# A change to a kernel

A Trainium2 kernel in raw Bass. Each change is traced through the code before it is run; then its result is given, and at the end why.

## The inputs

From the reference program:

~~~python
kernel_name = 'mk_conv_preact_d2_conv_nchw64_8ecc4f'
_drawn_inputs = setup_inputs
def setup_inputs(seed: int = 0):
    np.random.seed(seed)
    _w = jnp.asarray
    def _rec_inputs():
        import jax
        import jax.numpy as jnp
        _gk = jax.random.key(seed)
        x = -0.000125 + 0.9999 * jax.random.normal(jax.random.fold_in(_gk, 1), (8, 64, 256, 256), jnp.float32)
        return x
    x = _rec_inputs()
    def _L0_conv_setup():
        import jax, jax.numpy as jnp
        import numpy as np
        from jax import lax
        KERNEL = 3
        STRIDE = 1
        PADDING = 1
        DILATION = 1
        key = jax.random.key(seed)
        k1, k2, k3, k4, k5 = jax.random.split(key, 5)
        B, C, H, W = (8, 64, 256, 256)
        x = jax.random.normal(k1, (B, C, H, W), dtype=jnp.float32)
        depthwise_weights = jax.random.normal(k2, (C, 1, KERNEL, KERNEL), dtype=jnp.float32)
        pointwise_weights = jax.random.normal(k3, (C, C, 1, 1), dtype=jnp.float32)
        attention_weights = jax.random.normal(k4, (C, C), dtype=jnp.float32)
        global_attention_weight = jax.random.normal(k5, (C, C), dtype=jnp.float32)
        return {'x': x, 'depthwise_weights': depthwise_weights, 'pointwise_weights': pointwise_weights, 'attention_weights': attention_weights, 'global_attention_weight': global_attention_weight}
    _L0_conv_all = _L0_conv_setup()
    _L0_conv_in = {k: v for k, v in _L0_conv_all.items() if k in ('depthwise_weights', 'pointwise_weights', 'attention_weights', 'global_attention_weight', )}
    del _L0_conv_all
    def _L1_conv_setup():
        import jax, jax.numpy as jnp
        import numpy as np
        from jax import lax
        B, CIN, COUT, K, H, W = (32, 64, 64, 3, 160, 160)
        STRIDE, PAD = (1, 1)
        key = jax.random.key(seed)
        kx, kw = jax.random.split(key)
        x = jax.random.normal(kx, (B, CIN, H, W), dtype=jnp.float32)
        fan_in, fan_out = (CIN * K * K, COUT * K * K)
        std = float(np.sqrt(2.0 / (fan_in + fan_out)))
        w = jax.random.normal(kw, (COUT, CIN, K, K), dtype=jnp.float32) * std
        return {'x': x, 'w': w}
    _L1_conv_all = _L1_conv_setup()
    _L1_conv_in = {k: v for k, v in _L1_conv_all.items() if k in ('w', )}
    del _L1_conv_all
    return {
        "x": x,
        "L0_conv_depthwise_weights": _L0_conv_in["depthwise_weights"],
        "L0_conv_pointwise_weights": _L0_conv_in["pointwise_weights"],
        "L0_conv_attention_weights": _L0_conv_in["attention_weights"],
        "L0_conv_global_attention_weight": _L0_conv_in["global_attention_weight"],
        "L1_conv_w": _L1_conv_in["w"],
    }
def setup_inputs(seed=0):
    import zlib
    import numpy as np
    out = dict(_drawn_inputs(seed))
    spreads = {}
    factors = {}
    for name, (base, spread) in spreads.items():
        noise = np.random.default_rng([zlib.crc32(name.encode()), seed]).standard_normal(out[name].shape)
        drawn = base * np.exp(spread * noise) if base else spread * noise
        out[name] = jnp.asarray(drawn.astype(out[name].dtype))
    for name, factor in factors.items():
        out[name] = (out[name] * factor).astype(out[name].dtype)
    return out
~~~

## The kernel

This version passes the check below. Parts that the changes do not touch are left out, as marked.

~~~python
from contextlib import ExitStack
import concourse.bass as bass
import numpy as np
from concourse import mybir
F32 = mybir.dt.float32
F16 = mybir.dt.float16
I16 = mybir.dt.int16
I32 = mybir.dt.int32
ALU = mybir.AluOpType
ACT = mybir.ActivationFunctionType
AX = mybir.AxisListType
RMAX = bass.bass_isa.ReduceOp.max
ds = bass.ds
C = 64
G = 4
RING = 41
LAG = 3
BEFORE = 34
SLOTS = 13
PLACES = 16
PIECES = 16
EPS = 1e-5
PACK = 1536.0
MAGIC = 12582912.0
XSCALE = 64.0
WEXP = 2.0 ** 13
PSCALE = 2.0 ** 12
class Chunk:
    def __init__(self, n):
        self.i = n % 32
        self.par = n % 2
        self.q = n % 4
        self.z = n % 3
    def at(self, number):
        return self.i == number
def conv_preact(nc, x, att, gatt, pwT, dw, w1T, w1n, ident, same_group, members, out):
    NB, _, H, W = x.shape
    NP = H // 2
    NC = NP // G
    NH = NC // 2
    HW = W // 2
    PW = W + 2
    HPW = HW + 2
    CE = G * W
    NPIECE = NC // PIECES if NC % PIECES == 0 else 1
    NPIECES = NC // NPIECE
    assert NC == 32
    xv = x.rearrange("b c (s r) w -> b r c s w", r=2)
    ov = out.rearrange("b c (s r) w -> b r c s w", r=2)
    def place(img, i):
        return (img * NC + i) % RING * CE
    def taken(img, ch):
        at = place(img, ch.i)
        first = 0 if ch.at(0) else 1
        if ch.at(NC - 1):
            return [(at + W, 1, G - 1)]
        after = place(img, ch.i + 1)
        if after == at + CE:
            return [(at + first * W, first, G + 1 - first)]
        return [(at + first * W, first, G - first), (after, G, 1)]
    def kept(ch):
        if ch.at(0):
            return [(G * ch.z, 0, 1), (G * ch.z + 1, 1, G)]
        return [(G * ch.z + 1, 1, G - 1 if ch.at(NC - 1) else G)]
    def again(ch):
        return [(0, G, 1)] if ch.z == 2 and not ch.at(NC - 1) else []
    def packed(ch):
        if ch.at(0):
            return [(0, 0, 1), (1, 1, G)]
        if ch.q < 3:
            return [(G * ch.q + 1, 1, G)]
        return [(G * ch.q + 1, 1, G - 1)] + ([] if ch.at(NC - 1) else [(0, G, 1)])
    def shared(ch):
        return G - 1 if ch.at(NC - 1) else G
    def together(ch):
        return [(0, 0, G + 1)] if ch.at(0) else kept(ch) + again(ch)
    def swaps(ch):
        return ([(G * ch.z, 0, 1)] if ch.at(0) else []) + [(G * ch.z + 1, 1, shared(ch))] + again(ch)
    def xh_count(n):
        return 32 * sum(len(swaps(Chunk(m))) for m in range(n % 2, n + 1, 2) if m > 0)
    def buf(ch, j):
        return 2 * G - 1 if j == 0 else G * ch.par + j - 1
    ALL = NB * NC
    def parts_at(t):
        return range(NC, NC + 3) if t == 0 else range(t + BEFORE, t + BEFORE + 1)
    AGGR_STEP, SCALE_STEP = NC - 3, NC - 2
    with ExitStack() as ctx:
        def sb(name, shape, dt):
            return ctx.enter_context(nc.sbuf_tensor(name, shape, dt))
        def sem(name):
            return ctx.enter_context(nc.semaphore(name))
        psA = ctx.enter_context(nc.psum_tensor("psA", [128, 2, CE], F32))
        psB = ctx.enter_context(nc.psum_tensor("psB", [128, 2, CE // 2], F32))
        psL = ctx.enter_context(nc.psum_tensor("psL", [128, 2, CE // 2], F32))
        psP = psL[:, 1, :]
        ring = sb("ring", [128, RING * CE], F32)
        xc = sb("xc", [128, G + 1, W], F32)
        xn = sb("xn", [128, 2 * G, PW], F16)
        xh = sb("xh", [128, SLOTS, PW], F16)
        xl = sb("xl", [128, SLOTS, PW], F16)
        sg = sb("sg", [128, G + 1, PW], F16)
# ... lines 102 to 108 left out
        W1 = sb("W1", [128, 3, 3, C], F16)
        bnt = sb("bnt", [128, 2 * NC, 6], F32)
        colp = sb("colp", [128, 2, NC], F32)
        smalls = sb("smalls", [128, 90], F32)
        sums = smalls[:, 0:12].rearrange("p (a k) -> p a k", a=2)
# ... lines 114 to 116 left out
        small = smalls[0:C, 58:66].rearrange("p (a k) -> p a k", a=2)
        wst, aggr = smalls[:, 40:48], smalls[:, 48:50]
        aggr4 = smalls[:, 50:58].rearrange("p (a k) -> p a k", a=2)
        st4 = smalls[:, 58:66].rearrange("p (a k) -> p a k", a=2)
        st, columns = smalls[:, 66:78], smalls[:, 78:89]
        MG = sb("MG", [128, 128], F32)
# ... lines 123 to 134 left out
        MT = nflat[:, 3 * C:4 * C]
        U2, soft = (nflat[0:C, k * C:(k + 2) * C].rearrange("p (a c) -> p a c", a=2) for k in (4, 6))
        GG = nflat[0:C, 8 * C:10 * C]
        w1t = pk[:].rearrange("p s w -> p (s w)")[:, 0:2 * 9 * C].bitcast(F32).rearrange("p (t c) -> p t c", t=9)
        w1s = xflat[:, 768:1056].bitcast(F16).rearrange("p (t c) -> p t c", t=9)
        magic, spare, early, mean0, rstd0, border, nmean_even, nmean_odd, osc, wmean, shift0 = (
            columns[:, k:k + 1] for k in range(11))
# ... lines 142 to 149 left out
        stats_chain = sem("stats_chain")
# ... lines 151 to 164 left out
        gg_rdy = sem("gg_ready")
        bn_done = sem("bn_done")
        xc_rdy = sem("xc_ready")
        xn_rdy = sem("xhigh_plain_ready")
        xh_rdy = sem("xhigh_ready")
        xh_in = [sem("xhigh_swapped_even"), sem("xhigh_swapped_odd")]
        right_rdy = sem("right_signs_scaled")
        xh_first = sem("xhigh_first_ready")
        xl_rdy = sem("xlow_ready")
        a_mm = sem("a_products")
        a_post = sem("a_added")
        straight_left = sem("straight_left_bank")
        cross_left = sem("crossing_left_bank")
        sign_left = sem("crossing_left_signs")
        products_done = sem("products_done")
        sums_done = sem("shared_products_done")
        sh_rdy = sem("row_sums_high_ready")
        pf_rdy = sem("shared_result_ready")
        norm_rdy = sem("normalisation_ready")
        lo_rdy = sem("low_weights_ready")
        border_rdy = sem("border_ready")
        prep_done = sem("preparation_done")
        avg_rdy = sem("avg_ready")
        mean1_rdy = sem("mean1_ready")
        sg_rdy = sem("signs_ready")
        pk_rdy = sem("packed_ready")
        b_mm = sem("b_products")
        rnd_rdy = sem("rounded_ready")
        suma_rdy = sem("suma_ready")
        y_rdy = sem("y_ready")
        aggr_rdy = sem("aggr_ready")
        gath_rdy = sem("stats_gathered")
        var_rdy = sem("var_ready")
        sqrt_rdy = sem("sqrt_ready")
        LO, HI = (0, C), (C, 128)
        def ld_count(g):
            return (g - NC) // 2 + 1
        block = ctx.enter_context(nc.Block())
        @block.sync
        def _(sp):
            def load_chunk(g):
                img, i = divmod(g, NC)
                if g >= NC + 2:
                    sp.wait_ge(ld[g % 2], 32 * (ld_count(g) - 1))
                if g >= RING:
                    sp.wait_ge(stored[(g - RING) % 2], 32 * ((g - RING) // 2 + 1))
                elif g == RING - 1:
                    sp.wait_ge(prep_done, 1)
                    sp.wait_ge(w_rdy, 3)
                at = place(img, i)
                for r in range(2):
                    sp.dma_start(ring[64 * r:64 * r + 64, at:at + CE],
                                 xv[img, r, :, i * G:i * G + G, :]).then_inc(ld[g % 2], 16)
            def swap_high(n):
                ch = Chunk(n)
                sp.wait_ge(xn_rdy, n + 1)
                if n >= 2:
                    sp.wait_ge(products_done, n - 1)
                for (i0, i1), (o0, o1) in ((LO, HI), (HI, LO)):
                    for slot, j, rows in swaps(ch):
                        k = buf(ch, j)
                        sp.dma_start(xh[o0:o1, slot:slot + rows, :],
                                     xn[i0:i1, k:k + rows, :]).then_inc(xh_in[n % 2], 16)
            def store_chunk(g):
                img, i = divmod(g, NC)
                sp.wait_ge(y_rdy, g + 1)
                if g >= 2:
                    sp.wait_ge(stored[g % 2], 32 * (g // 2))
                at = place(img, i)
                for r in range(2):
                    sp.dma_start(ov[img, r, :, i * G:i * G + G, :],
                                 ring[64 * r:64 * r + 64, at:at + CE]).then_inc(stored[g % 2], 16)
            for p in range(NPIECES):
                lo, hi = p * NPIECE, (p + 1) * NPIECE
                sp.dma_start(ring[0:64, lo * CE:hi * CE], xv[0, 0, :, lo * G:hi * G, :]).then_inc(piece_in[p], 16)
            sp.wait_ge(piece_in[NPIECES - 3], 32)
            for g in range(NC, RING):
                load_chunk(g)
            for t in range(ALL):
                if t + 1 < ALL:
                    swap_high(t + 1)
                if RING <= t + RING - LAG - 3 < ALL:
                    load_chunk(t + RING - LAG - 3)
                if t > LAG:
                    store_chunk(t - LAG - 1)
            for g in range(ALL - LAG - 1, ALL):
                store_chunk(g)
            for g in (ALL - 2, ALL - 1):
                sp.wait_ge(stored[g % 2], 32 * (g // 2 + 1))
        @block.gpsimd
        def _(pool):
            for k, src in enumerate((att, gatt)):
                nc.gpsimd.dma_start(attx[:, k, :], src).then_inc(att_in, 16)
            for dst, src in ((pwt, pwT), (idt, ident), (grp[:], same_group), (member, members), (dwt[0:C], dw),
                             (dwt[C:128], dw)):
                nc.gpsimd.dma_start(dst, src).then_inc(w_in, 16)
            for edge in (0, PW - 1):
                nc.gpsimd.memset(xh[:, :, edge:edge + 1], 0.0).then_inc(pz, 1)
                nc.gpsimd.memset(xl[:, :, edge:edge + 1], 0.0).then_inc(pz, 1)
            nc.gpsimd.memset(magic[:], MAGIC).then_inc(pz, 1)
# ... lines 265 to 277 left out
            for edge in (0, PW - 1):
                nc.gpsimd.memset(sg[:, :, edge:edge + 1], 0.0).then_inc(pz, 1)
                nc.gpsimd.memset(xn[:, :, edge:edge + 1], 0.0).then_inc(pz, 1)
            def low_part(n):
                ch = Chunk(n)
                pool.wait_ge(xn_rdy, n + 1)
                for slot, j, rows in kept(ch) + again(ch):
                    k = buf(ch, j)
                    ins = nc.gpsimd.tensor_tensor(xl[:, slot:slot + rows, 1:W + 1], xc[:, j:j + rows],
                                                  xn[:, k:k + rows, 1:W + 1], ALU.subtract)
                ins.then_inc(xl_rdy, 1)
            def pack(n):
                pool.wait_ge(right_rdy, n + 1)
                for slot, j, rows in packed(Chunk(n)):
                    here = pk[:, slot:slot + rows]
                    ins = nc.gpsimd.tensor_tensor(here, here, sg[:, j:j + rows, 0:HPW], ALU.add)
                ins.then_inc(pk_rdy, 1)
# ... lines 295 to 303 left out
        def _(act):
            def load_pieces(first, end):
                for p in range(first, end):
                    lo, hi = p * NPIECE, (p + 1) * NPIECE
                    nc.scalar.dma_start(ring[64:128, lo * CE:hi * CE],
                                        xv[0, 1, :, lo * G:hi * G, :]).then_inc(piece_in[p], 16)
            load_pieces(0, 6)
            for k in range(2):
                act.wait_ge(chain, 4)
                nc.scalar.activation(expd[:, k, :], attx[:, k, :], ACT.Exp, bias=small[:, k, 1:2],
                                     accum_out=small[:, k, 2:3]).then_inc(exps, 1)
            load_pieces(6, 10)
            act.wait_ge(w1_in, 16 * 4)
            nc.scalar.activation(w1s, w1t, ACT.Sign).then_inc(w1sign, 1)
            act.wait_ge(exps, 2)
            nc.scalar.activation(early[0:C, :], small[:, 1, 2:3], ACT.Sqrt)
            act.wait_ge(w1sign, 1)
            for (p0, p1), rows in ((LO, (1, 0, 2)), (HI, (2, 1, 0))):
                for k, dy in enumerate(rows):
                    ins = nc.scalar.activation(W1[p0:p1, :, k, :], w1s[p0:p1, 3 * dy:3 * dy + 3, :], ACT.Copy)
            ins.then_inc(w_rdy, 1)
            load_pieces(10, 12)
            act.wait_ge(mt_rdy, 1)
            for (p0, p1), rows in ((LO, (2, 1, 0)), (HI, (0, 1, 2))):
                for k, dy in enumerate(rows):
                    for dx in range(3):
                        ins = nc.scalar.activation(W0f[p0:p1, dx, k, :], MT[p0:p1, :], ACT.Copy,
                                                   scale=dwt[p0:p1, 3 * dy + dx:3 * dy + dx + 1])
                if p0 == 0:
                    load_pieces(12, 14)
            ins.then_inc(w0_blocks, 1)
            act.wait_ge(w0_blocks, 1)
            nc.scalar.activation(W0t, W0f, ACT.Abs).then_inc(abs_rdy, 1)
            load_pieces(14, NPIECES)
            act.wait_ge(scale_rdy, 1)
            nc.scalar.activation(W0t, W0f, ACT.Copy, scale=wst[:, 5:6]).then_inc(w0_rdy, 1)
            nc.scalar.activation(W0h[:], W0f, ACT.Copy, scale=wst[:, 5:6]).then_inc(w0_rdy, 1)
            for p0, p1 in (LO, HI):
                ins = nc.scalar.activation(idw[p0:p1, :], idt, ACT.Copy, scale=PSCALE)
            ins.then_inc(w_rdy, 1)
            act.wait_ge(pz, 15)
            def high_part(n):
                ch = Chunk(n)
                act.wait_ge(xc_rdy, n + 1)
                if n == 0:
                    nc.scalar.activation(xh[C:128, 0:G + 1, 1:W + 1], xc[0:C], ACT.Copy).then_inc(xh_rdy, 1)
                    return
                if n >= 2:
                    act.wait_ge(products_done, n - 1)
                    act.wait_ge(xl_rdy, n - 1)
                    act.wait_ge(sh_rdy, n - 1)
                if n > 1 and ch.at(1):
                    act.wait_ge(xh_in[0], xh_count(n - 1))
                for slot, j, rows in kept(ch):
                    k = buf(ch, j)
                    ins = nc.scalar.activation(xn[:, k:k + rows, 1:W + 1], xc[:, j:j + rows], ACT.Copy)
                ins.then_inc(xn_rdy, 1)
            def signs(n):
                img, i = divmod(n, NC)
                ch = Chunk(n)
                if ch.at(0):
                    act.wait_ge(mean1_rdy, img + 1)
                act.wait_ge(a_post, n + 1 if ch.at(NC - 1) else n + 2)
                if n > 0:
                    act.wait_ge(pk_rdy, n)
                pieces = taken(img, ch)
                if ch.at(0):
# ... lines 371 to 376 left out
                if n >= 3:
                    act.wait_ge(b_mm, n - 2)
                act.wait_ge(sg_rdy, n + 1)
                for slot, j, rows in packed(ch):
                    ins = nc.scalar.activation(pk[:, slot:slot + rows], sg[:, j:j + rows, HW:PW], ACT.Copy,
                                               scale=PACK)
                ins.then_inc(right_rdy, 1)
            def keep_shared(n):
                act.wait_ge(sums_done, n + 1)
                if n > 0:
                    act.wait_ge(a_mm, n)
                at = 2 * n % 4 * W
                nc.scalar.activation(pf[:, at:at + 2 * W], psP, ACT.Copy, scale=1.0 / PSCALE).then_inc(pf_rdy, 1)
            def round_b(n):
                act.wait_ge(b_mm, n + 1)
                if n >= 1:
                    act.wait_ge(y_rdy, n)
                nc.scalar.activation(rnd[:], psB[:, n % 2], ACT.Identity, bias=magic[:, 0:1],
                                     scale=1.0 / PACK).then_inc(rnd_rdy, 1)
            def square_root(img):
                act.wait_ge(var_rdy, img + 1)
                nc.scalar.activation(st[:, 6:7], st[:, 5:6], ACT.Sqrt).then_inc(sqrt_rdy, 1)
            square_root(0)
# ... lines 400 to 415 left out
        def _(pe):
# ... lines 417 to 427 left out
            def mean_average(img):
                pe.wait_ge(border_rdy, img + 1)
                if img > 0:
                    pe.wait_ge(y_rdy, img * NC - LAG)
                pe.matmul(psL[:, 0, 8:9], MG[:], border, start=True, stop=True).then_inc(avg_rdy, 1)
            def gather_stats(img):
                if img > 0:
                    pe.wait_ge(y_rdy, (img - 1) * NC + SCALE_STEP - LAG - 1)
                pe.wait_ge(aggr_rdy, img + 1)
                pe.matmul(psL[:, 0, 0:8], grp[:], aggr4.rearrange("p a k -> p (a k)"), start=True,
                          stop=True).then_inc(gath_rdy, 1)
            def columns(ch, first, pairs, width):
                slot = G * ch.z + first
                return [(slot if slot >= 0 else SLOTS - 2, pairs, 0, pairs * width)]
            def sign_columns(ch, first):
                slot = (G * ch.q + first) % PLACES
                cut = min(G, PLACES - slot)
                out = [(slot, cut, 0, cut * HW)]
                if cut < G:
                    out.append((0, G - cut, cut * HW, G * HW))
                return out
            def above_of(ch, g):
                if ch.at(0) and g == 0:
                    return [(G * ch.z, 1, W, 2 * W)]
                return columns(ch, 2 * g - 1, 2, W)
            def below_of(ch, g):
                below = columns(ch, 2 * g + 1, 2, W)
                if ch.at(NC - 1) and g == 1:
                    return [(below[0][0], 1, 0, W)]
                return below
            def piece(out0, src0, bank, weights, src, places, width, start, stop):
                for k, (slot, rows, c0, c1) in enumerate(places):
                    mm = pe.matmul(bank[out0:out0 + C, c0:c1], weights[src0:src0 + C, :],
                                   src[src0:src0 + C, slot:slot + rows, width[0]:width[0] + width[1]],
                                   start=start and k == 0, stop=stop and k + 1 == len(places))
                return mm
            def pair(cross, bank, src, dx, width, low, high, start, stop):
                piece(0, C if cross else 0, bank, low[0], src, low[1], (dx, width), start, stop)
                return piece(C, 0 if cross else C, bank, high[0], src, high[1], (dx, width), start, stop)
            def bank_of(ch, g):
                return psA[:, ch.par, 2 * W * g:2 * W * g + 2 * W]
            def own_high(ch, g, dx, cross, start):
                wt, at = W0h[:, dx, 1 if cross else 0, :], columns(ch, 2 * g, 2, W)
                return pair(cross, bank_of(ch, g), xh, dx, W, (wt, at), (wt, at), start, False)
            def beside_high(ch, g, dx):
                wt = W0h[:, dx, 2, :]
                return pair(False, bank_of(ch, g), xh, dx, W, (wt, above_of(ch, g)), (wt, below_of(ch, g)), False, False)
            def own_rest(ch, g, dx):
                wt, at = W0l[:, dx, 0, :], columns(ch, 2 * g, 2, W)
                return pair(False, bank_of(ch, g), xh, dx, W, (wt, at), (wt, at), False, False)
            def beside_rest(ch, g, dx):
                wt = W0l[:, dx, 2, :]
                return pair(False, bank_of(ch, g), xh, dx, W, (wt, above_of(ch, g)), (wt, below_of(ch, g)), False, False)
            def own_rest_natural(ch, dx):
                wt, k = W0l[:, dx, 3, :], buf(ch, 2)
                return pair(True, bank_of(ch, 1), xn, dx, W, (wt, [(k, 2, 0, 2 * W)]), (wt, [(k, 2, 0, 2 * W)]),
                            False, False)
            def centre_low(ch, g, dx):
                wt, at = W0h[:, dx, 1, :], columns(ch, 2 * g, 2, W)
                return pair(False, bank_of(ch, g), xl, dx, W, (wt, at), (wt, at), False, False)
            def own_low(ch, g, dx):
                wt, at = W0h[:, dx, 2, :], columns(ch, 2 * g, 2, W)
                return pair(True, bank_of(ch, g), xl, dx, W, (wt, at), (wt, at), False, False)
            def beside_low(ch, g, dx):
                wt = W0h[:, dx, 0, :]
                return pair(True, bank_of(ch, g), xl, dx, W, (wt, above_of(ch, g)), (wt, below_of(ch, g)), False, False)
            def first_row(ch, dx, cross):
                wt, at = W0l[:, dx, 1, :], columns(ch, 0, 1, W)
                return pair(cross, bank_of(ch, 0), xh, dx, W, (wt, at), (wt, at), False, False)
            def shared_rows(ch, dx):
                for half, rows in ((0, (0, 3)), (1, (1, 2))):
                    count = 1 if half == 0 and ch.at(NC - 1) else 2
                    at, step = rows[0], rows[1] - rows[0]
                    k0 = C * (1 - half)
                    mm = pe.matmul(psP[C * half:C * half + C, 0:count * W], W0l[k0:k0 + C, dx, 1, :],
                                   sh[k0:k0 + C, at:at + step * (count - 1) + 1:step, dx:dx + W],
                                   start=dx == 0, stop=dx == 2)
                return mm
# ... lines 506 to 523 left out
            def sign_own(ch, dx, cross, start, stop=False):
                at = sign_columns(ch, 0)
                return pair(cross, psB[:, ch.par], pk, dx, HW, (W1[:, dx, 0, :], at), (W1[:, dx, 1, :], at),
                            start, stop)
            def sign_beside(ch, dx):
                above = sign_columns(ch, -1)
                if ch.at(0):
                    above = [(0, G - 1, HW, G * HW)]
                below = sign_columns(ch, 1)
                if ch.at(NC - 1):
                    below = [(below[0][0], G - 1, 0, (G - 1) * HW)]
                return pair(True, psB[:, ch.par], pk, dx, HW, (W1[:, dx, 2, :], above), (W1[:, dx, 2, :], below),
                            False, False)
            def straight_signs(u, j):
                if j == 0:
                    pe.wait_ge(sign_left, u + 1)
                mm = sign_own(Chunk(u), j, False, False, j == 2)
                if j == 2:
                    mm.then_inc(b_mm, 1)
            def crossing_signs(u, j):
                ch = Chunk(u)
                if j == 0:
                    pe.wait_ge(pk_rdy, u + 1)
                    if u >= 2:
                        pe.wait_ge(suma_rdy, u - 1)
                if j < 3:
                    mm = sign_own(ch, j, True, j == 0)
                else:
                    mm = sign_beside(ch, j - 3)
                if j == 5:
                    mm.then_inc(sign_left, 1)
            def crossing(t, k):
# ... lines 556 to 565 left out
                elif k < 10:
                    if k == 7:
                        pe.wait_ge(xl_rdy, t + 1)
                    own_low(ch, 1, k - 7)
                elif k < 13:
# ... lines 571 to 634 left out
            for t in range(ALL):
# ... lines 636 to 639 left out
                else:
                    pe.wait_ge(xh_in[t % 2], xh_count(t))
                if t >= 2:
                    pe.wait_ge(a_post, t - 1)
                for k in range(31):
                    crossing(t, k)
                    straight(t, k)
                    if a == 1 and k == 4:
                        mean_average(img)
                    if a == SCALE_STEP and k == 4 and img + 1 < NB:
                        gather_stats(img + 1)
            pe.wait_ge(products_done, ALL)
            pe.wait_ge(pf_rdy, ALL)
            add_shared(ALL - 1, True)
            add_shared(ALL - 1, False).then_inc(a_mm, 1)
            for u in range(ALL - LAG, ALL):
                for j in range(6):
                    crossing_signs(u, j)
# ... lines 658 to 660 left out
        def _(dve):
            done = [0]
            def link(ins):
                done[0] += 1
                ins.then_inc(chain, 1)
                dve.wait_ge(chain, done[0])
            def bn_tuples(src, s):
                for g in range(CE // 512):
                    ins = nc.vector.bn_stats(bnt[:, ds(2 * s + g, 1), :].rearrange("p a s -> p (a s)"),
                                             src[:, 512 * g:512 * g + 512])
                return ins
            def edge_columns(at, rows):
                return ring[:, at:at + rows * W].rearrange("p (s w) -> p w s", s=rows)[:, 0:W:W - 1, :]
            def take_borders(img, i):
                at = place(img, i)
                ins = None
                if img > 0:
                    ins = nc.vector.reduce_sum(colp[:, :, i], edge_columns(at, G), AX.X)
                for edge, (p0, p1), lo in ((0, LO, at), (NC - 1, HI, at + CE - W)):
                    if i == edge:
                        nc.vector.reduce_sum(sums[p0:p1, img % 2, 1:2], ring[p0:p1, lo:lo + W], AX.X)
                        ins = nc.vector.tensor_copy(sums[p0:p1, img % 2, 4:6], ring[p0:p1, lo:lo + W:W - 1])
                return ins
            def stats_piece(p):
                lo, hi = p * NPIECE, (p + 1) * NPIECE
                dve.wait_ge(piece_in[p], 32)
                for i in range(lo, hi):
                    at = place(0, i)
                    ins = bn_tuples(ring[:, at:at + CE], i)
                    ins = take_borders(0, i) or ins
                return ins
            stats_piece(0)
            dve.wait_ge(att_in, 16 * 2)
            for k in range(2):
                link(nc.vector.reduce_max(small[:, k, 0:1], attx[:, k, :], AX.X))
                link(nc.vector.tensor_scalar(small[:, k, 1:2], small[:, k, 0:1], -1.0, None, ALU.mult))
            stats_piece(1)
            stats_piece(2)
            dve.wait_ge(exps, 2)
            for k in range(2):
                link(nc.vector.reciprocal(small[:, k, 3:4], small[:, k, 2:3]))
                ins = nc.vector.tensor_scalar(soft[:, k, :], expd[:, k, :], small[:, k, 3:4], None, ALU.mult)
            ins.then_inc(gt_rdy, 1)
            stats_piece(3)
# ... lines 705 to 722 left out
            for (p0, p1), y in ((LO, 2), (HI, 0)):
                nc.vector.reduce_sum(parts6[p0:p1, 0, 3:4], dwt[p0:p1, 3 * y:3 * y + 3], AX.X)
                for k, dx in ((4, 2), (5, 0)):
                    nc.vector.tensor_copy(coef[p0:p1, k:k + 1], dwt[p0:p1, 3 * y + dx:3 * y + dx + 1])
            link(nc.vector.reduce_sum(parts6[:, 0, 4:5], parts6[:, 0, 0:3], AX.X))
            nc.vector.tensor_scalar(coef[:, 0:1], parts6[:, 0, 4:5], float(H // 2 * W), None, ALU.mult)
            nc.vector.tensor_scalar(coef[:, 1:2], parts6[:, 0, 3:4], -1.0, None, ALU.mult)
            for k, dx in ((2, 2), (3, 0)):
                ins = nc.vector.tensor_scalar(coef[:, k:k + 1], parts6[:, 0, dx:dx + 1], -1.0, None, ALU.mult)
            ins.then_inc(prep_done, 1)
            stats_piece(7)
# ... lines 734 to 737 left out
            dve.wait_ge(abs_rdy, 1)
            nc.vector.reduce_max(wst[:, 0:1], w0tf, AX.X).then_inc(amax_rdy, 1)
            stats_piece(11)
            stats_piece(12)
            dve.wait_ge(amax_all, 1)
            link(nc.vector.tensor_scalar(wst[:, 2:3], wst[:, 1:2], 1e-30, None, ALU.max))
            link(nc.vector.tensor_scalar(wst[:, 3:4].bitcast(I32), wst[:, 2:3].bitcast(I32), 0x7F800000, None,
                                         ALU.bitwise_and))
            link(nc.vector.reciprocal(wst[:, 4:5], wst[:, 3:4]))
            nc.vector.tensor_scalar(wst[:, 5:6], wst[:, 4:5], WEXP, None, ALU.mult).then_inc(scale_rdy, 1)
            nc.vector.tensor_scalar(osc[:], wst[:, 3:4], 1.0 / (WEXP * XSCALE), None, ALU.mult)
            for p in range(13, NPIECES):
                ins = stats_piece(p)
            class Steps:
                def __init__(self, sem, each, img, k=0):
                    self.sem, self.count = sem, img * each + k
                def link(self, ins):
                    self.count = self.count + 1
                    ins.then_inc(self.sem, 1)
                    dve.wait_ge(self.sem, self.count)
            STATS_STEPS = 10
            def take_part(g):
                img, i = divmod(g, NC)
                dve.wait_ge(ld[g % 2], 32 * ld_count(g))
                at = place(img, i)
                bn_tuples(ring[:, at:at + CE], i)
                take_borders(img, i).then_inc(bn_done, 1)
            def stats_parts(img):
                steps = Steps(stats_chain, STATS_STEPS, img)
                if img > 0:
                    dve.wait_ge(bn_done, img * NC)
                nc.vector.memset(spare[:], 0.0)
                steps.link(nc.vector.bn_aggr(aggr, bnt[:].rearrange("p n s -> p (n s)")))
                nc.vector.tensor_scalar(aggr4[:, 0, :], member, aggr[:, 0:1], None, ALU.mult)
                nc.vector.tensor_scalar(aggr4[:, 1, :], member, aggr[:, 1:2], None,
                                        ALU.mult).then_inc(aggr_rdy, 1)
                nc.vector.tensor_copy(sums[:, img % 2, 0:1], aggr[:, 0:1])
                nc.vector.reduce_sum(sums[:, img % 2, 2:4], colp[:] if img > 0 else edge_columns(0, H // 2), AX.X)
            def stats_of_group(img):
                dve.wait_ge(gath_rdy, img + 1)
                steps = Steps(stats_chain, STATS_STEPS, img, 1)
                nc.vector.reduce_sum(st[:, 3:4], psL[:, 0, 4:8], AX.X)
                steps.link(nc.vector.reduce_sum(st[:, 2:3], psL[:, 0, 0:4], AX.X))
                steps.link(nc.vector.tensor_scalar(st4[:, 0, :], psL[:, 0, 0:4], 4.0, st[:, 2:3], ALU.mult,
                                                   ALU.subtract))
                steps.link(nc.vector.scalar_tensor_tensor(out=st4[:, 1, :], in0=st4[:, 0, :], scalar=0.25,
                                                          in1=st4[:, 0, :], op0=ALU.mult, op1=ALU.mult,
                                                          accum_out=st[:, 4:5]))
                nc.vector.tensor_scalar(st[:, 5:6], st[:, 4:5], st[:, 3:4], EPS, ALU.add,
                                        ALU.add).then_inc(var_rdy, 1)
            def scale_of_group(img):
                steps = Steps(stats_chain, STATS_STEPS, img, 4)
                dve.wait_ge(xc_rdy, img * NC)
                steps.link(nc.vector.tensor_copy(mean0[:], st[:, 2:3]))
                dve.wait_ge(sqrt_rdy, img + 1)
                steps.link(nc.vector.reciprocal(st[:, 7:8], st[:, 6:7]))
                steps.link(nc.vector.scalar_tensor_tensor(out=st[:, 9:10], in0=st[:, 5:6], scalar=st[:, 7:8],
                                                          in1=st[:, 7:8], op0=ALU.mult, op1=ALU.mult))
                steps.link(nc.vector.tensor_scalar(st[:, 10:11], st[:, 9:10], -0.5 * XSCALE, 1.5 * XSCALE, ALU.mult,
                                                   ALU.add))
                steps.link(nc.vector.tensor_tensor(rstd0[:], st[:, 10:11], st[:, 7:8], ALU.mult))
                nc.vector.scalar_tensor_tensor(out=shift0[:], in0=mean0[:], scalar=-1.0, in1=rstd0[:], op0=ALU.mult,
                                               op1=ALU.mult).then_inc(norm_rdy, 1)
                dve.wait_ge(norm_rdy, img + 1)
            def border_of_group(img):
                steps = Steps(stats_chain, STATS_STEPS, img, 9)
                steps.link(nc.vector.scalar_tensor_tensor(out=parts6[:, 0, :], in0=counts, scalar=mean0[:, 0:1],
                                                          in1=sums[:, img % 2, :], op0=ALU.mult, op1=ALU.subtract))
                nc.vector.scalar_tensor_tensor(out=parts6[:, 1, :], in0=parts6[:, 0, :], scalar=rstd0[:, 0:1],
                                               in1=coef, op0=ALU.mult, op1=ALU.mult,
                                               accum_out=border).then_inc(border_rdy, 1)
            def mean_of_x1(img):
                dve.wait_ge(avg_rdy, img + 1)
                nc.vector.tensor_scalar(nmean1[img % 2], psL[:, 0, 8:9], 4.0 / (2 * H * W * XSCALE), mean0[:, 0:1],
                                        ALU.mult, ALU.subtract).then_inc(mean1_rdy, 1)
                dve.wait_ge(mean1_rdy, img + 1)
            def normalise(img, ch):
                n = img * NC + ch.i
                for at, j, rows in taken(img, ch):
                    ins = nc.vector.tensor_scalar(xc[:, j:j + rows], ring[:, at:at + rows * W], mean0[:, 0:1],
                                                  rstd0[:, 0:1], ALU.subtract, ALU.mult)
                ins.then_inc(xc_rdy, 1)
            def sums_high(n):
                ch = Chunk(n)
                rows, lo = shared(ch), G * ch.z + 1
                if n > 0:
                    dve.wait_ge(xn_rdy, n + 1)
                    dve.wait_ge(xh_in[n % 2], xh_count(n))
                    dve.wait_ge(sums_done, n)
                k = buf(ch, 1)
                nc.vector.tensor_tensor(sh[:, 0:rows], xn[:, k:k + rows], xh[:, lo:lo + rows],
                                        ALU.add).then_inc(sh_rdy, 1)
            def add_layer0(img, ch):
                dve.wait_ge(a_mm, img * NC + ch.i + 1)
                at = place(img, ch.i)
                here = ring[:, at:at + CE]
                nc.vector.scalar_tensor_tensor(out=here, in0=psA[:, ch.par, :], scalar=osc[:, 0:1], in1=here,
                                               op0=ALU.mult, op1=ALU.add).then_inc(a_post, 1)
            def halves(img, ch):
                at = place(img, ch.i)
                here = ring[:, at:at + CE].rearrange("p (s w) -> p s w", s=G)
                return here, rnd[:].bitcast(I16)[:, :, 0:2 * HW:2], psL[:, 0, 0:G * HW].rearrange("p (s w) -> p s w", s=G)
            def add_left(img, ch):
                n = img * NC + ch.i
                here, right, left = halves(img, ch)
                if n > 0:
                    dve.wait_ge(y_rdy, n)
                dve.wait_ge(rnd_rdy, n + 1)
                nc.vector.scalar_tensor_tensor(out=left, in0=right, scalar=-PACK,
                                               in1=psB[:, ch.par, 0:G * HW].rearrange("p (s w) -> p s w", s=G),
                                               op0=ALU.mult, op1=ALU.add).then_inc(suma_rdy, 1)
                dve.wait_ge(suma_rdy, n + 1)
                nc.vector.scalar_tensor_tensor(out=here[:, :, 0:HW], in0=left, scalar=wmean[:, 0:1],
                                               in1=here[:, :, 0:HW], op0=ALU.mult, op1=ALU.add)
            def add_right(img, ch):
                here, right, left = halves(img, ch)
                nc.vector.scalar_tensor_tensor(out=here[:, :, HW:W], in0=right, scalar=wmean[:, 0:1],
                                               in1=here[:, :, HW:W], op0=ALU.mult,
                                               op1=ALU.add).then_inc(y_rdy, 1)
            def of(g):
                return g // NC, Chunk(g)
            link(ins)
            stats_parts(0)
            stats_of_group(0)
            scale_of_group(0)
            dve.wait_ge(w_rdy, 3)
            normalise(*of(0))
            dve.wait_ge(xc_rdy, 1)
            nc.vector.tensor_copy(xn[:, 2 * G - 1:2 * G, 1:W + 1], xc[:, 0:1])
            nc.vector.tensor_copy(xn[:, 0:G, 1:W + 1], xc[:, 1:G + 1]).then_inc(xn_rdy, 1)
            nc.vector.tensor_copy(xh[0:C, 0:G + 1, 1:W + 1], xc[C:128]).then_inc(xh_first, 1)
            border_of_group(0)
            dve.wait_ge(xh_first, 1)
            dve.wait_ge(xn_rdy, 1)
            dve.wait_ge(xh_rdy, 1)
            dve.wait_ge(xl_rdy, 1)
            normalise(*of(1))
            for t in range(ALL):
                img, a = divmod(t, NC)
                sums_high(t)
                if t > 0:
                    add_layer0(*of(t - 1))
                if a == SCALE_STEP and img + 1 < NB:
                    stats_of_group(img + 1)
                if a == 1:
                    mean_of_x1(img)
                if t > LAG:
                    add_left(*of(t - LAG - 1))
                for g in parts_at(t):
                    if g < ALL:
                        take_part(g)
                if t > LAG:
                    add_right(*of(t - LAG - 1))
                if img + 1 < NB:
                    if a == AGGR_STEP:
                        stats_parts(img + 1)
                    elif a == SCALE_STEP:
                        scale_of_group(img + 1)
                if t + 2 < ALL:
                    dve.wait_ge(xl_rdy, t + 2)
                    normalise(*of(t + 2))
                if a == SCALE_STEP and img + 1 < NB:
                    border_of_group(img + 1)
            add_layer0(*of(ALL - 1))
            for g in range(ALL - LAG - 1, ALL):
                add_left(*of(g))
                add_right(*of(g))
def kernel(x, L0_conv_depthwise_weights, L0_conv_pointwise_weights, L0_conv_attention_weights,
           L0_conv_global_attention_weight, L1_conv_w):
    import concourse.bacc as bacc
    from concourse.bass_utils import run_bass_kernel_spmd
    w1 = np.asarray(L1_conv_w)
    pair = (np.arange(128) % C) // 2
    arrays = {
        "x": x,
# ... lines 913 to 918 left out
        "ident": np.eye(C, dtype=np.float32),
        "same_group": 0.25 * (pair[:, None] == pair[None, :]).astype(np.float32),
        "members": np.eye(4, dtype=np.float32)[2 * (np.arange(128) // C) + np.arange(128) % 2],
    }
    arrays = {f"in_{k}": np.ascontiguousarray(v) for k, v in arrays.items()}
    nc = bacc.Bacc("TRN2", target_bir_lowering=False, num_devices=1)
    args = [nc.dram_tensor(k, v.shape, F32, kind="ExternalInput").ap() for k, v in arrays.items()]
    out = nc.dram_tensor("out_y", arrays["in_x"].shape, F32, kind="ExternalOutput").ap()
# ... lines 927 to 930 left out
~~~

## The check

Each version is built for the chip and then run in the instruction-level simulator with its race detector on. The run must end, and the outputs must be finite and agree with the reference within bounds. A version can fail by a data race, a semaphore race, a deadlock, NaN or inf, wrong values, a read of memory that it has not written, or a refusal by the build. The simulator fills memory that was never written with NaN and refuses most reads of bytes that still belong to an earlier tile.

## Change 1, to the kernel above

~~~diff
--- before.py
+++ after.py
@@ -74,16 +74,17 @@
         return G - 1 if ch.at(NC - 1) else G
     def together(ch):
         return [(0, 0, G + 1)] if ch.at(0) else kept(ch) + again(ch)
-    def swaps(ch):
-        return ([(G * ch.z, 0, 1)] if ch.at(0) else []) + [(G * ch.z + 1, 1, shared(ch))] + again(ch)
+    def singles(ch):
+        return ([(G * ch.z, 0, 1)] if ch.at(0) else []) + again(ch)
     def xh_count(n):
-        return 32 * sum(len(swaps(Chunk(m))) for m in range(n % 2, n + 1, 2) if m > 0)
+        return 32 * (n // 2 if n % 2 == 0 else n // 2 + 1)
     def buf(ch, j):
         return 2 * G - 1 if j == 0 else G * ch.par + j - 1
     ALL = NB * NC
     def parts_at(t):
         return range(NC, NC + 3) if t == 0 else range(t + BEFORE, t + BEFORE + 1)
-    AGGR_STEP, SCALE_STEP = NC - 3, NC - 2
+    JOIN_STEP, AGGR_STEP, SCALE_STEP = NC - 9, NC - 3, NC - 2
+    JOINED = JOIN_STEP + BEFORE - NC + 1
     with ExitStack() as ctx:
         def sb(name, shape, dt):
             return ctx.enter_context(nc.sbuf_tensor(name, shape, dt))
@@ -220,11 +221,10 @@
                 sp.wait_ge(xn_rdy, n + 1)
                 if n >= 2:
                     sp.wait_ge(products_done, n - 1)
+                k, lo, rows = buf(ch, 1), G * ch.z + 1, shared(ch)
                 for (i0, i1), (o0, o1) in ((LO, HI), (HI, LO)):
-                    for slot, j, rows in swaps(ch):
-                        k = buf(ch, j)
-                        sp.dma_start(xh[o0:o1, slot:slot + rows, :],
-                                     xn[i0:i1, k:k + rows, :]).then_inc(xh_in[n % 2], 16)
+                    sp.dma_start(xh[o0:o1, lo:lo + rows, :],
+                                 xn[i0:i1, k:k + rows, :]).then_inc(xh_in[n % 2], 16)
             def store_chunk(g):
                 img, i = divmod(g, NC)
                 sp.wait_ge(y_rdy, g + 1)
@@ -243,11 +243,11 @@
             for t in range(ALL):
                 if t + 1 < ALL:
                     swap_high(t + 1)
+                if t > LAG + 1:
+                    store_chunk(t - LAG - 2)
                 if RING <= t + RING - LAG - 3 < ALL:
                     load_chunk(t + RING - LAG - 3)
-                if t > LAG:
-                    store_chunk(t - LAG - 1)
-            for g in range(ALL - LAG - 1, ALL):
+            for g in range(ALL - LAG - 2, ALL):
                 store_chunk(g)
             for g in (ALL - 2, ALL - 1):
                 sp.wait_ge(stored[g % 2], 32 * (g // 2 + 1))
@@ -352,8 +352,9 @@
                     act.wait_ge(products_done, n - 1)
                     act.wait_ge(xl_rdy, n - 1)
                     act.wait_ge(sh_rdy, n - 1)
-                if n > 1 and ch.at(1):
-                    act.wait_ge(xh_in[0], xh_count(n - 1))
+                for (i0, i1), (o0, o1) in ((LO, HI), (HI, LO)):
+                    for slot, j, rows in singles(ch):
+                        nc.scalar.activation(xh[o0:o1, slot:slot + rows, 1:W + 1], xc[i0:i1, j:j + rows], ACT.Copy)
                 for slot, j, rows in kept(ch):
                     k = buf(ch, j)
                     ins = nc.scalar.activation(xn[:, k:k + rows, 1:W + 1], xc[:, j:j + rows], ACT.Copy)
@@ -675,7 +676,10 @@
                 at = place(img, i)
                 ins = None
                 if img > 0:
-                    ins = nc.vector.reduce_sum(colp[:, :, i], edge_columns(at, G), AX.X)
+                    return nc.vector.reduce_sum(colp[:, :, i], edge_columns(at, G), AX.X)
+                return edge_row(img, i) or ins
+            def edge_row(img, i):
+                at, ins = place(img, i), None
                 for edge, (p0, p1), lo in ((0, LO, at), (NC - 1, HI, at + CE - W)):
                     if i == edge:
                         nc.vector.reduce_sum(sums[p0:p1, img % 2, 1:2], ring[p0:p1, lo:lo + W], AX.X)
@@ -755,27 +759,40 @@
                     self.count = self.count + 1
                     ins.then_inc(self.sem, 1)
                     dve.wait_ge(self.sem, self.count)
-            STATS_STEPS = 10
+            STATS_STEPS = 12
             def take_part(g):
                 img, i = divmod(g, NC)
                 dve.wait_ge(ld[g % 2], 32 * ld_count(g))
                 at = place(img, i)
                 bn_tuples(ring[:, at:at + CE], i)
                 take_borders(img, i).then_inc(bn_done, 1)
+            flat = bnt[:].rearrange("p n s -> p (n s)")
+            cut = 12 * JOINED
+            first_tuples, joined, last_tuples = flat[:, 0:cut], flat[:, cut - 3:cut], flat[:, cut - 3:12 * NC]
+            def join_tuples(img):
+                steps = Steps(stats_chain, STATS_STEPS, img)
+                dve.wait_ge(bn_done, (img - 1) * NC + JOINED)
+                steps.link(nc.vector.bn_aggr(aggr, first_tuples))
+                nc.vector.memset(joined[:, 0:1], float(JOINED * CE))
+                nc.vector.tensor_copy(joined[:, 1:2], aggr[:, 0:1])
+                steps.link(nc.vector.tensor_scalar(joined[:, 2:3], aggr[:, 1:2], float(JOINED * CE), None, ALU.mult))
             def stats_parts(img):
-                steps = Steps(stats_chain, STATS_STEPS, img)
+                steps = Steps(stats_chain, STATS_STEPS, img, 2)
                 if img > 0:
                     dve.wait_ge(bn_done, img * NC)
                 nc.vector.memset(spare[:], 0.0)
-                steps.link(nc.vector.bn_aggr(aggr, bnt[:].rearrange("p n s -> p (n s)")))
+                steps.link(nc.vector.bn_aggr(aggr, last_tuples if img > 0 else flat))
                 nc.vector.tensor_scalar(aggr4[:, 0, :], member, aggr[:, 0:1], None, ALU.mult)
                 nc.vector.tensor_scalar(aggr4[:, 1, :], member, aggr[:, 1:2], None,
                                         ALU.mult).then_inc(aggr_rdy, 1)
+            def edge_sums(img):
                 nc.vector.tensor_copy(sums[:, img % 2, 0:1], aggr[:, 0:1])
                 nc.vector.reduce_sum(sums[:, img % 2, 2:4], colp[:] if img > 0 else edge_columns(0, H // 2), AX.X)
+                if img > 0:
+                    edge_row(img, NC - 1)
             def stats_of_group(img):
                 dve.wait_ge(gath_rdy, img + 1)
-                steps = Steps(stats_chain, STATS_STEPS, img, 1)
+                steps = Steps(stats_chain, STATS_STEPS, img, 3)
                 nc.vector.reduce_sum(st[:, 3:4], psL[:, 0, 4:8], AX.X)
                 steps.link(nc.vector.reduce_sum(st[:, 2:3], psL[:, 0, 0:4], AX.X))
                 steps.link(nc.vector.tensor_scalar(st4[:, 0, :], psL[:, 0, 0:4], 4.0, st[:, 2:3], ALU.mult,
@@ -786,7 +803,7 @@
                 nc.vector.tensor_scalar(st[:, 5:6], st[:, 4:5], st[:, 3:4], EPS, ALU.add,
                                         ALU.add).then_inc(var_rdy, 1)
             def scale_of_group(img):
-                steps = Steps(stats_chain, STATS_STEPS, img, 4)
+                steps = Steps(stats_chain, STATS_STEPS, img, 6)
                 dve.wait_ge(xc_rdy, img * NC)
                 steps.link(nc.vector.tensor_copy(mean0[:], st[:, 2:3]))
                 dve.wait_ge(sqrt_rdy, img + 1)
@@ -800,7 +817,7 @@
                                                op1=ALU.mult).then_inc(norm_rdy, 1)
                 dve.wait_ge(norm_rdy, img + 1)
             def border_of_group(img):
-                steps = Steps(stats_chain, STATS_STEPS, img, 9)
+                steps = Steps(stats_chain, STATS_STEPS, img, 11)
                 steps.link(nc.vector.scalar_tensor_tensor(out=parts6[:, 0, :], in0=counts, scalar=mean0[:, 0:1],
                                                           in1=sums[:, img % 2, :], op0=ALU.mult, op1=ALU.subtract))
                 nc.vector.scalar_tensor_tensor(out=parts6[:, 1, :], in0=parts6[:, 0, :], scalar=rstd0[:, 0:1],
@@ -857,7 +874,11 @@
             def of(g):
                 return g // NC, Chunk(g)
             link(ins)
+            spare_steps = Steps(stats_chain, STATS_STEPS, 0)
+            spare_steps.link(nc.vector.memset(spare[:], 0.0))
+            spare_steps.link(nc.vector.memset(spare[:], 0.0))
             stats_parts(0)
+            edge_sums(0)
             stats_of_group(0)
             scale_of_group(0)
             dve.wait_ge(w_rdy, 3)
@@ -877,27 +898,33 @@
                 sums_high(t)
                 if t > 0:
                     add_layer0(*of(t - 1))
-                if a == SCALE_STEP and img + 1 < NB:
+                scaling = a == SCALE_STEP and img + 1 < NB
+                if scaling:
                     stats_of_group(img + 1)
                 if a == 1:
                     mean_of_x1(img)
                 if t > LAG:
                     add_left(*of(t - LAG - 1))
+                if scaling:
+                    scale_of_group(img + 1)
+                if t + 2 < ALL:
+                    dve.wait_ge(xl_rdy, t + 2)
+                    normalise(*of(t + 2))
                 for g in parts_at(t):
                     if g < ALL:
                         take_part(g)
                 if t > LAG:
                     add_right(*of(t - LAG - 1))
                 if img + 1 < NB:
-                    if a == AGGR_STEP:
+                    if a == 10:
+                        edge_row(img + 1, 0)
+                    elif a == JOIN_STEP:
+                        join_tuples(img + 1)
+                    elif a == AGGR_STEP:
                         stats_parts(img + 1)
-                    elif a == SCALE_STEP:
-                        scale_of_group(img + 1)
-                if t + 2 < ALL:
-                    dve.wait_ge(xl_rdy, t + 2)
-                    normalise(*of(t + 2))
-                if a == SCALE_STEP and img + 1 < NB:
-                    border_of_group(img + 1)
+                    elif a == NC - 1:
+                        edge_sums(img + 1)
+                        border_of_group(img + 1)
             add_layer0(*of(ALL - 1))
             for g in range(ALL - LAG - 1, ALL):
                 add_left(*of(g))
~~~

### Trace

1. The hunks in order.
- `swaps` becomes `singles` (row 0 of an image, the repeated slot 0), and `xh_count` becomes 32 per swap. `JOIN_STEP` = 23 and `JOINED` = 23+34-32+1 = 26.
- `swap_high`: one DMA per half, from xn to xh rows lo..lo+rows.
- SP loop: the store goes before the load and comes one step later (`t - LAG - 2`). The tail starts at ALL-5.
- `high_part`: the `xh_in[0]` wait goes; ScalarE writes the single rows of xh from xc.
- `take_borders` splits; `edge_row` writes sums columns 1 and 4:6.
- `STATS_STEPS` = 12; `join_tuples` works on bnt and aggr; `edge_sums` is split from `stats_parts`; chain offsets shift.
- Start: two linked memsets of spare.
- DVE loop: `scale_of_group` and `normalise` come before `take_part`; `edge_row` at a=10, the join at a=23, `edge_sums` and `border_of_group` at a=31.

2. `xh_count`. Swap 1 posts 2×16 on xh_in[1]: n=1 gives 32, n=3 gives 64. n=2 gives 32 and n=4 gives 64, because chunk 0 is never swapped. n=255 gives 32·128. Swap n+2 waits `products_done` n+1, and PE reached that after its wait on swap n, so two swaps never share a semaphore in flight.

3. Do the ScalarE singles overwrite slots in use? n=2 (z=2) writes slot 0 after `products_done` ≥ 1, so chunk 0 has been read. n=32 (z=2) writes slots 8 and 0. Slot 8 last held chunk 28's row 4, read last by chunk 29, while `products_done` ≥ 31 covers chunk 30. Chunk 31 (z=1) reads slots 3..7 only. n=64 writes slot 4, and chunk 63 has no row 4. `sums_high` never reads slot 0, and `sh_rdy` covers its older reads. PE gets the new rows through xn_rdy, the later ScalarE increment, then SP's DMA and xh_in. The edge columns are zeroed by Pool under `pz`. The cross-half copy has the same operand form as the n=0 copy: 64 partitions starting at 0 or 64, fp32 to fp16, which is legal.

4. What did the removed wait guard? `buf(ch, 0)` is xn row 7, which the DMA of chunk 32 used to read while ScalarE for chunk 33 writes rows 4..7. That DMA now reads rows 0..3 only. Pool's `low_part(32)` still reads row 7, but ScalarE's `xc_rdy` ≥ 34 comes from `normalise(33)`, behind DVE's `xl_rdy` ≥ 33. The removal is covered.

5. Stores and loads. At step t the store is chunk t-5, then load t+35 waits for chunk t-6, issued a step earlier. At t=6, load 41 waits stored[0] ≥ 32, which is chunk 0 alone; chunk 2 has not been issued. The store of t-5 needs y_rdy t-4, raised at DVE step t-1. DVE step t needs chunk t+34, loaded at SP step t-1. There is no cycle. The last in-loop store is 251-1 = 250, since t=255 gives 250, and the tail takes 251..255.

6. Chain counts: join 2, parts 1 (3), group 3 (6), scale 5 (11), border 1 (12). Image 0's two memsets stand in for the join. The counts agree.

7. The join. At t=23, `take_part(57)` is i=25 and bn_done reaches 26, the wait's value. The first `bn_aggr` is linked before the three values at 309..311 are replaced, and the last of those writes is linked too. `last_tuples` is 384-309 = 75 wide, 25 triples. That `bn_aggr` accepts a leading triple of other count is not settled by a skill text. The Trainium skill does not say.

8. `scale_of_group` at a=30 still precedes `normalise(32)` in the same step. It waits xc_rdy ≥ 32, raised by `normalise(31)` at t=29, so it does not wait on itself. `norm_rdy` is waited before `normalise` reads rstd0 and mean0.

9. `edge_row(img + 1, 0)` at a=10, img=0, reads chunk 32, taken at t=0 and still raw until `add_layer0` at t=33. Its sums parity was last read one image before. `edge_row(1, 31)` at t=31 reads chunk 63, taken at t=29 and still unmodified.

10. Is `colp` still image 1's when `edge_sums(1)` runs at t=31? `take_part(64)` at t=30 writes `colp[:, :, 0]`, and `take_part(65)` at t=31 writes `colp[:, :, 1]`, both for image 2. Then `nc.vector.reduce_sum(sums[:, img % 2, 2:4], colp[:] ...)` takes all 32 columns. Formerly this ran at t=29, before chunk 64 was taken. So 2 of the 32 column groups are another image's. This disturbs only border terms divided by 2·H·W, so its effect on the output may be small.

11. Is that read even ordered? `take_part(65)` increments bn_done, but between it and `edge_sums(1)` stands only `add_right(27)`, which has no wait. The `bn_done` wait lives in `stats_parts`, at t=29 with value 32. DVE reads colp column 1 behind its own write with no semaphore. The Vector engine page of the Trainium skill states that the pipeline flush does not make a same-engine read after write safe; one intervening op removed the measured staleness, but that is not a semaphore ordering.

12. A closer pair follows directly. `edge_sums(1)` ends with `edge_row(img, NC - 1)`, whose last instruction is `tensor_copy(sums[p0:p1, img % 2, 4:6], ...)`. It has no increment or wait. `border_of_group(img + 1)` then only builds `Steps(..., 11)`, which issues nothing, and its first instruction reads `in1=sums[:, img % 2, :]`, all six columns. Its `link` waits after that read. Columns 0 to 5 on partitions 64..127 include bytes just written by the neighbouring instruction, and columns 0 and 2:4 come from the instructions before. Formerly the sums were written at a=29 and read at a=30 after the waits on stats_chain and norm_rdy. For image 0 `edge_sums(0)` is still followed by those chains. The first uncovered case is t=31, image 1, on every schedule.

13. Does another wait happen to cover it? At t=31, `xl_rdy` and `xc_rdy` waits come before `take_part`; after it DVE waits on nothing until the border's link. A semaphore value waited for before these instructions cannot cover them. The rest of the kernel links each such dependent pair, for example `dve.wait_ge(suma_rdy, n + 1)` between the two halves of `add_left`.

14. Omitted parts: add_shared, crossing, straight, signs and kernel are partly unseen; nothing in them can add a wait to DVE's printed sequence.

15. Ranking. The unordered write and read of sums at t=31 is certain on all schedules, with the colp pair just before it in the same step. The stale-image colp values come after as a numeric fault, perhaps within bounds. Slots, counts and stores hold. The forecast is a data race on the Vector engine's own sums and colp.

Verdict before the run: it fails with a data race (chance of passing: 6 in 100).

### Result

The version failed with a data race.

~~~text
RaceCondition: Single-core race (core 0)
READ(colp) without proper synchronization with prior op WRITE(colp) which is DVE instruction #431, but this READ is only synchronized with DVE instructions through #426.
Prior Instruction I-45233 : DVE TensorReduce out=[dt.float32@colp_set+1:[[64, 128], [32, 2]]] in=[dt.float32@ring_set+24576:[[41984, 128], [255, 2], [256, 4]]] op=AluOpType.add axis=AxisListType.X  update:S[bn_done]++1
Current Instruction I-45236 : DVE TensorReduce out=[dt.float32@smalls_set+8:[[90, 128], [1, 2]]] in=[dt.float32@colp_set:[[64, 128], [32, 2], [1, 32]]] op=AluOpType.add axis=AxisListType.X 
~~~

## Trying a fix

Step 11 found it: DVE #431 is `take_part(65)` writing `colp` column 1, and the reader is `reduce_sum` in `edge_sums(1)`, synchronized through #426. Steps 10 and 12 share the cause. Reading beside `stats_parts`, after its `bn_done` wait and before chunk 64, mends all three; a wait alone leaves step 10.

~~~diff
--- before.py
+++ after.py
@@ -923,6 +923,6 @@
                     elif a == AGGR_STEP:
                         stats_parts(img + 1)
+                        edge_sums(img + 1)
                     elif a == NC - 1:
-                        edge_sums(img + 1)
                         border_of_group(img + 1)
             add_layer0(*of(ALL - 1))
~~~

At t=29 `bn_done` ≥ 32 covers all 32 image-1 columns, chunk 63 is loaded, and `aggr` is linked. The chain waits at t=30 order `sums` before the border reads it at t=31. Chain counts stay 12. The remaining risks are `bn_aggr` with its joined leading triple of another count and the place of `square_root` in left-out ScalarE lines; both belong to the change and look likely to hold. Chance of passing: 82 in 100.

The patched version passed the check.

In the simulator the race detector reports no race, and the joined `bn_aggr` and the earlier `scale_of_group` pass; the patched version was not run on a chip. The patch cures the fault with no wait added. It gives up the late place of `edge_sums`, back at a=29, and keeps the border at a=31. A `colp` with two parities, as `sums` has, plus waits before the two reads, could keep the late place.

## Why change 1 failed

Queue order and the pipeline flush do not order a same-engine read after a write; the Vector engine page of the Trainium skill gives that rule. Before the change the `colp` read stood in `stats_parts` behind `dve.wait_ge(bn_done, img * NC)`, one step ahead of the next image's first chunk, and the waits at a=30 stood between the writes of `sums` and the border.

On a chip, the reported pair has two instructions between, and the page measured one as enough to remove staleness. Still, `colp` column 0 would give image 2's sums to image 1's border term whatever the timing, and so would column 1 unless its read was stale; the size of that error was not measured. The adjacent `sums` write and read after it match the page's stale case more closely.

The trace in hindsight. The forecast was right, and step 11 decided it. Step 12's `sums` pair is real by the code, comes later in the same step and was not reported; in the patched version the waits at t=30 stand between its write and its read. Step 10's stale columns are absent there too, since the read is at t=29. Step 9 is false in "last read one image before": for image 1 nothing had read that parity, and for image 3 the last reader is `border_of_group(1)`, two images earlier; its conclusion stands. Step 13 is false in placing an `xc_rdy` wait at t=31: in the loop DVE waits on `xc_rdy` only in `scale_of_group`, at a=30; its point that no wait follows `take_part` stands. Step 7's doubt about `bn_aggr` is settled for the simulator, as the patched version keeps the join and passed. Step 14 leaned on unseen lines only to set them aside.

To carry over. When a reduction over an accumulated buffer is moved later on the Vector engine, check that a wait still stands between the newest write and the read, and that later steps have not begun refilling the buffer for the next image.
